# A change to a kernel

A Trainium2 kernel in raw Bass. Each change is traced through the code before it is run; then its result is given, and at the end why.

## The inputs

From the reference program:

~~~python
kernel_name = 'mk_adj_ffn_d1_adj_r2_e9e28b'
~~~

The reference program's inputs, by name, type and shape:

~~~text
x: float32 [4096, 128]
adj: int32 [4096, 4096]
L0_gnn_weight: float32 [256, 128]
L0_gnn_bias: float32 [128]
L0_ffn_Wr: float32 [128, 8]
L0_ffn_br: float32 [8]
L0_ffn_W1: float32 [8, 128, 256]
L0_ffn_b1: float32 [8, 256]
L0_ffn_W2: float32 [8, 256, 128]
L0_ffn_b2: float32 [8, 128]
L0_ffn_gamma: float32 [128]
L0_ffn_beta: float32 [128]
~~~

## The kernel

This version passes the check below.

~~~python
import math
from contextlib import ExitStack
import concourse.bass as bass
from concourse import mybir
from concourse.alu_op_type import AluOpType as ALU
F32 = mybir.dt.float32
F32R = mybir.dt.float32r
F16 = mybir.dt.float16
F8 = mybir.dt.float8e4
I32 = mybir.dt.int32
U32 = mybir.dt.uint32
ACT = mybir.ActivationFunctionType
AX = mybir.AxisListType
def gnn_moe_kernel(nc, x, adj, gnn_weight, gnn_bias, Wr, br, W1, b1, W2, b2, gamma, beta, out):
    P = 128
    Q, L = 4, 32
    N, D = x.shape
    E, _, F = W1.shape
    T = N // P
    QS = N // Q
    QP = QS // 4
    EPS = 1e-5
    CAPACITY = float(math.ceil(N * 1.25 / E))
    TOPK = 2
    NC = F // P
    HC = TOPK * NC
    TC = 4
    NF = T // TC
    FW = TC * P
    LAST = T - 1
    HALVED = T - 3
    E4, E8 = 4, 8
    SLOTS = 16
    TURNS = 8
    DW = 2 * D + 1
    FILL, WARM = 10, 21
    with ExitStack() as ctx:
        def sb(name, shape, dt=F32):
            return ctx.enter_context(nc.sbuf_tensor(name, shape, dt))
        def sem(name):
            return ctx.enter_context(nc.semaphore(name))
        adj_home = [sb(f"adj_home{s}", [P, 2, Q, QS], F8) for s in range(SLOTS // 2)]
        adj_8 = [adj_home[s // 2][:, s % 2, :, :] for s in range(SLOTS)]
        turned_home = [sb(f"turned_home{s}", [P, 2, T // E4, P, E4], F8) for s in range(TURNS // 2)]
        adj_t = [turned_home[s // 2][:, s % 2, :, :, :] for s in range(TURNS)]
        y_parts = sb("y_parts", [P, T, DW], F16)
        x_res = sb("x_res", [P, T, D])
        xs = sb("xs", [P, T, D])
        xn_hi = sb("xn_hi", [P, T * P], F32R)
        xn_lo = sb("xn_lo", [P, T * P], F32R)
        w1_hi = sb("w1_hi", [P, TOPK * F], F32R)
        w1_lo = sb("w1_lo", [P, TOPK * F], F32R)
        b1_rows = sb("b1_rows", [E * NC, P])
        b1_all = sb("b1_all", [P, E * NC])
        wg = sb("wg", [P, 2, D])
        bg_all = sb("bg_all", [P, D])
        wr = sb("wr", [P, E])
        br_all = sb("br_all", [P, E])
        gamma_all = sb("gamma_all", [P, D])
        beta_all = sb("beta_all", [P, D])
        ident = sb("ident", [P, P])
        avg = sb("avg", [P, P])
        neg_half = sb("neg_half", [P, 8])
        eps_const = sb("eps_const", [P, 2])
        ones_col = sb("ones_col", [P, 1])
        neg_one = sb("neg_one", [P, 1])
        e_const = sb("e_const", [P, TOPK])
        x_last = sb("x_last", [P, D])
        col_sum = sb("col_sum", [P, NF])
        bn6 = sb("bn6", [P, T, 6])
        mv1 = sb("mv1", [P, T, 2])
        rstd1 = sb("rstd1", [P, T])
        bn6b = sb("bn6b", [P, 2, 6])
        mv2 = sb("mv2", [P, T, 2])
        var2 = sb("var2", [P, 1])
        rstd2 = sb("rstd2", [P, T])
        rdeg = sb("rdeg", [P, 2])
        scale_16 = sb("scale_16", [P, 1], F16)
        scale_32 = sb("scale_32", [P, 2])
        (NEG_MAX_1, EXP_1, SUM_1, INV_SUM_1, WR_MEAN, CAPPED, TOP, NEG_MAX_2, EXP_2, SUM_2, INV_SUM_2, BELOW_TOP, EXP_3,
         SUM_3, INV_SUM_3, TOP_WEIGHTS, REST_SUM, WR_SUMS, WR_REST, UNREAD) = range(20)
        route = sb("route", [P, 20, E])
        top_idx = sb("top_idx", [P, 8], U32)
        b1_sel = sb("b1_sel", [P, TOPK, NC])
        b2_sel = sb("b2_sel", [P, D])
        was_8 = [adj_home[s][:, :, :, :].rearrange("p h m s -> p (h m s)").bitcast(F32) for s in range(SLOTS // 2)]
        was_turned = [turned_home[s][:, :, :, :, :].rearrange("p h b r e -> p (h b r e)").bitcast(F32) for s in range(2)]
        w2_sel = was_8[5][:, 0:HC * D].rearrange("p (k d) -> p k d", k=HC)
        hid = [[was_turned[s][:, k * FW:(k + 1) * FW] for k in range(HC)] for s in range(2)]
        w1_all = was_8[0]
        w2_all = was_8[1].rearrange("p (k d) -> p k d", k=E * NC)
        b2_all = was_8[2][:, 0:E * D]
        x_turned = [xs[:, s * TC:(s + 1) * TC, :].rearrange("p t d -> p (t d)") for s in range(2)]
        w_squared = xs[:, 2 * TC, :]
        def slots(home, n, tiles):
            return [was_8[home][:, n * FW + s * tiles * D:n * FW + (s + 1) * tiles * D]
                    .rearrange("p (t d) -> p t d", t=tiles) for s in range(2)]
        skip, ysum, centred = slots(3, 0, TC), slots(3, 2, 2), slots(3, 3, 2)
        result = [slots(4, s, 2) for s in range(2)]
        bn6c = [sb(f"bn6c{h}", [P, 2, 6]) for h in range(2)]
        mv3 = [sb(f"mv3_{h}", [P, 2, 2]) for h in range(2)]
        var3 = [sb(f"var3_{h}", [P, 2]) for h in range(2)]
        rstd3 = [sb(f"rstd3_{h}", [P, 2]) for h in range(2)]
        bank = [ctx.enter_context(nc.psum_tensor(f"bank{i}", [P, 512], F32)) for i in range(8)]
        p_agg = [bank[s][:, 0:DW] for s in range(4)]
        p_wmean, p_wsq = bank[0][:, 0:2 * D], bank[1][:, 0:D]
        p_turn = [bank[4], bank[5]]
        p_col, p_logit, p_b1 = bank[7][:, 0:1], bank[6][:, 0:E], bank[7][:, P:P + E * NC]
        p_y = [[bank[4 + 2 * s + h][:, 0:2 * P] for h in range(2)] for s in range(2)]
        def p_lin(t, part):
            g, j = t // TC, t % TC
            home = (bank[6], bank[7], bank[2], bank[3])[2 * (g % 2) + j // 2]
            c = (j % 2) * 2 * D + part * D
            return home[:, c:c + D]
        x_in = [sem(f"x_in{h}") for h in range(2)]
        wg_in = sem("wg_in")
        weights_in = sem("weights_in")
        half_in = [sem(f"half_in{k}") for k in range(2)]
        last_in = [sem(f"last_in{k}") for k in range(Q)]
        consts_set = sem("consts_set")
        w1_in = sem("w1_in")
        w2_in = sem("w2_in")
        b2_in = sem("b2_in")
        norm_in = sem("norm_in")
        adj_in = [sem(f"adj_in{s}") for s in range(SLOTS)]
        pool_step = sem("pool_step")
        wmean_done = sem("wmean_done")
        wc_done = sem("wc_done")
        wsq_done = sem("wsq_done")
        wsq_summed = sem("wsq_summed")
        wsq_max = sem("wsq_max")
        inv_rms = sem("inv_rms")
        scale_done = sem("scale_done")
        w_scaled = sem("w_scaled")
        scale_spread = sem("scale_spread")
        bn1_done = sem("bn1_done")
        stats1_done = sem("stats1_done")
        rstd1_done = sem("rstd1_done")
        xt_done = sem("xt_done")
        xt_copied = sem("xt_copied")
        lin_done = sem("lin_done")
        y_hi_done = sem("y_hi_done")
        y_lo_done = sem("y_lo_done")
        self_added = sem("self_added")
        bias_added = sem("bias_added")
        turned = sem("turned")
        agg_done = sem("agg_done")
        rdeg_done = sem("rdeg_done")
        hi_added = sem("hi_added")
        x2_done = sem("x2_done")
        bn2_done = sem("bn2_done")
        stats2_done = sem("stats2_done")
        var2_done = sem("var2_done")
        rstd2_done = sem("rstd2_done")
        norm2_done = sem("norm2_done")
        beta_added = sem("beta_added")
        xnt_done = sem("xnt_done")
        xnt_copied = sem("xnt_copied")
        xn_lo_done = sem("xn_lo_done")
        w1_ready = sem("w1_ready")
        b1_ready = sem("b1_ready")
        chain = sem("chain")
        col_summed = sem("col_summed")
        wr_scaled = sem("wr_scaled")
        b1_turned = sem("b1_turned")
        b1_kept = sem("b1_kept")
        logits_done = sem("logits_done")
        exp_asked = sem("exp_asked")
        exp_done = sem("exp_done")
        w2_ready = sem("w2_ready")
        sel_done = sem("sel_done")
        last_less_mean = sem("last_less_mean")
        weigh = sem("weigh")
        top_exp_done = sem("top_exp_done")
        hid_mm_done = sem("hid_mm_done")
        gelu_done = sem("gelu_done")
        y_mm_done = sem("y_mm_done")
        skip_done = sem("skip_done")
        ysum_done = sem("ysum_done")
        bn3_done = sem("bn3_done")
        stats3_done = sem("stats3_done")
        var3_done = sem("var3_done")
        rstd3_done = sem("rstd3_done")
        centred_done = sem("centred_done")
        result_done = sem("result_done")
        pool_result_done = sem("pool_result_done")
        scaled_3 = sem("scaled_3")
        stored = [[sem(f"stored{s}_{h}") for h in range(2)] for s in range(2)]
        x_q = x.rearrange("(q h b a e) f -> h q a b (e f)", q=Q, h=2, a=L, e=E8)
        out_t = out.rearrange("(q b a e) f -> b e q a f", q=Q, a=L, e=E8)
        adj_v = adj.rearrange("(m b c e) (q s) -> b e q c m s", m=Q, c=L, e=E8, q=Q)
        block = ctx.enter_context(nc.Block())
        def load_x(queue, h, q):
            queue.dma_start(x_res[L * q:L * q + L, h * T // 2:(h + 1) * T // 2, :], x_q[h, q]).then_inc(x_in[h], 16)
        @block.sync
        def _(sp):
            for h in range(2):
                for q in range(2):
                    load_x(sp, h, q)
            for dst, src in (
                    (bg_all[:, :], gnn_bias.partition_broadcast(P)),
                    (wr[:, :], Wr),
                    (br_all[:, :], br.partition_broadcast(P)),
                    (b1_rows[:, :], b1.rearrange("e (c f) -> (e c) f", c=NC))):
                sp.dma_start(dst, src).then_inc(weights_in, 16)
            sp.wait_ge(last_in[Q - 1], 16 * Q)
            sp.wait_ge(turned, 4 * (T - SLOTS + 4))
            sp.dma_start(w1_all.rearrange("d (e f) -> d e f", e=E), W1.rearrange("e d f -> d e f"))\
              .then_inc(w1_in, 16)
            sp.dma_start(w2_all, W2.rearrange("e (c f) d -> f (e c) d", c=NC)).then_inc(w2_in, 16)
            sp.wait_ge(turned, 4 * (T - SLOTS + 6))
            sp.dma_start(b2_all, b2.rearrange("e d -> (e d)").partition_broadcast(P)).then_inc(b2_in, 16)
            sp.dma_start(beta_all[:, :], beta.partition_broadcast(P)).then_inc(norm_in, 16)
            sp.dma_start(gamma_all[:, :], gamma.partition_broadcast(P)).then_inc(norm_in, 16)
            for p in range(2 * NF):
                s, h = p // 2 % 2, p % 2
                for t in range(2):
                    if p == 2 * NF - 3:
                        sp.wait_ge(pool_result_done, t + 1)
                    else:
                        sp.wait_ge(result_done, 2 * p + t + 1 - (2 if p > 2 * NF - 3 else 0))
                    sp.dma_start(out_t[(2 * p + t) // E8, (2 * p + t) % E8], result[s][h][:, t, :]).then_inc(stored[s][h], 16)
            for s in range(2):
                for h in range(2):
                    sp.wait_ge(stored[s][h], 16 * NF)
        @block.scalar
        def _(act):
            act.dma_start(wg[:, :, :], gnn_weight.rearrange("(h f) o -> f h o", h=2)).then_inc(wg_in, 16)
            for h in range(2):
                for q in range(2, Q):
                    load_x(act, h, q)
            def copy_xt(g):
                act.wait_ge(xt_done, g + 1)
                if g >= 2:
                    act.wait_ge(lin_done, TC * (g - 1))
                act.activation(x_turned[g % 2], p_turn[g % 2][:, :], ACT.Copy).then_inc(xt_copied, 1)
            def high_y(g):
                act.wait_ge(rstd1_done, g + 1)
                for t in range(TC * g, TC * g + TC):
                    act.wait_ge(lin_done, t // 2 * 2 + 2)
                    act.activation(y_parts[:, t, 0:D], p_lin(t, 0), ACT.Copy, scale=rstd1[:, t:t + 1])\
                       .then_inc(y_hi_done, 1)
            def keep_high(g):
                act.wait_ge(xnt_done, TC * g + TC)
                act.activation(xn_hi[:, g * FW:(g + 1) * FW], p_turn[g % 2][:, :], ACT.Copy,
                               accum_out=col_sum[:, g:g + 1]).then_inc(xnt_copied, 1)
            copy_xt(0)
            for g in range(1, NF + 1):
                if g < NF:
                    copy_xt(g)
                high_y(g - 1)
            for g in range(NF - 1):
                keep_high(g)
            act.wait_ge(exp_asked, 1)
            act.activation(route[:, EXP_1, :], p_logit, ACT.Exp, bias=route[:, NEG_MAX_1, 0:1],
                           accum_out=route[:, SUM_1, 0:1]).then_inc(exp_done, 1)
            act.wait_ge(exp_asked, 2)
            act.activation(route[:, EXP_2, :], route[:, TOP, :], ACT.Exp, bias=route[:, NEG_MAX_2, 0:1],
                           scale=route[:, INV_SUM_1, 0:1], accum_out=route[:, SUM_2, 0:1]).then_inc(exp_done, 1)
            act.activation(route[:, UNREAD, 0:1], neg_half[:, 0:1], ACT.Gelu)
            act.wait_ge(xnt_done, T)
            act.activation(xn_hi[:, (NF - 1) * FW:NF * FW], p_turn[(NF - 1) % 2][:, :], ACT.Copy).then_inc(xnt_copied, 1)
            for f in range(NF - 1):
                for k in range(HC):
                    if f == 0 and k % NC == 0:
                        act.wait_ge(b1_ready, k // NC + 1)
                    act.wait_ge(hid_mm_done, HC * f + k + 1)
                    if k == 0 and f >= 2:
                        act.wait_ge(y_mm_done, TC * f - TC)
                    act.activation(hid[f % 2][k], bank[k][:, :], ACT.Gelu,
                                   bias=b1_sel[:, k // NC, k % NC:k % NC + 1]).then_inc(gelu_done, 1)
            f = NF - 1
            act.wait_ge(y_mm_done, TC * f - TC)
            for h in range(2):
                part = slice(h * FW // 2, (h + 1) * FW // 2)
                for k in range(HC):
                    act.wait_ge(hid_mm_done, HC * f + HC * h + k + 1)
                    act.activation(hid[f % 2][k][:, part], bank[k][:, part], ACT.Gelu,
                                   bias=b1_sel[:, k // NC, k % NC:k % NC + 1]).then_inc(gelu_done, 1)
            f = NF - 2
            act.wait_ge(rstd3_done, 2 * NF - 2)
            act.wait_ge(centred_done, TC * NF - TC)
            act.wait_ge(stored[f % 2][1], f // 2 * 32)
            for t in range(2):
                act.activation(result[f % 2][1][:, t, :], centred[1][:, t, :], ACT.Copy, scale=rstd3[1][:, t:t + 1])\
                   .then_inc(scaled_3, 1)
        @block.gpsimd
        def _(pool):
            def load(i):
                s = i % SLOTS
                if i >= SLOTS:
                    pool.wait_ge(turned, 4 * (i - SLOTS) + 4)
                if i >= HALVED:
                    landings = last_in if i == LAST else (adj_in[s], half_in[i - HALVED])
                    cols = QS // len(landings)
                    for k, landed in enumerate(landings):
                        for q in (0, 2, 1, 3):
                            pool.dma_start(adj_8[s][L * q:L * q + L, :, k * cols:k * cols + cols],
                                           adj_v[i // E8, i % E8, q][:, :, k * cols:k * cols + cols]).then_inc(landed, 16)
                    return
                for q in (0, 2, 1, 3):
                    pool.dma_start(adj_8[s][L * q:L * q + L, :, :], adj_v[i // E8, i % E8, q]).then_inc(adj_in[s], 16)
            load(0)
            pool.memset(avg[:, :], 1.0 / P).then_inc(consts_set, 1)
            pool.memset(ident[:, :], 0.0).then_inc(pool_step, 1)
            pool.wait_ge(pool_step, 1)
            pool.affine_select(out=ident[:, :], in_=ident[:, :], compare_op=ALU.not_equal, fill=1.0, base=0,
                               pattern=[[-1, P]], channel_multiplier=1).then_inc(consts_set, 1)
            pool.memset(neg_half[:, :], -0.5).then_inc(consts_set, 1)
            pool.memset(eps_const[:, :], EPS).then_inc(consts_set, 1)
            pool.memset(ones_col[:, :], 1.0).then_inc(consts_set, 1)
            pool.memset(neg_one[:, :], -1.0).then_inc(weigh, 1)
            pool.memset(e_const[:, :], math.e).then_inc(weigh, 1)
            for i in range(1, 4):
                load(i)
            pool.wait_ge(consts_set, 5)
            pool.wait_ge(wsq_max, 1)
            pool.tensor_tensor(scale_32[:, 1:2], scale_32[:, 0:1], neg_half[:, 0:1], ALU.pow).then_inc(inv_rms, 1)
            def first_deviations(g):
                r = rstd1[:, TC * g:TC * g + TC]
                pool.wait_ge(stats1_done, TC * g + TC)
                pool.tensor_scalar(r, mv1[:, TC * g:TC * g + TC, 1], EPS, None, ALU.add).then_inc(pool_step, 1)
                pool.wait_ge(pool_step, 2 + g)
                pool.tensor_tensor(r, r, neg_half[:, 0:TC], ALU.pow).then_inc(rstd1_done, 1)
            for g in range(2):
                first_deviations(g)
            pool.wait_ge(scale_done, 1)
            pool.tensor_copy(y_parts[:, :, 2 * D:DW], scale_16[:, :].unsqueeze(1).broadcast_to([P, T, 1]))\
                .then_inc(scale_spread, 1)
            for g in range(2, NF):
                first_deviations(g)
                if g % 2 == 0 or g == NF - 1:
                    load(3 + (g + 1) // 2)
            pool.wait_ge(weights_in, 16 * 4)
            for g in range(NF):
                pool.wait_ge(self_added, TC * g + TC)
                pool.tensor_tensor(x_res[:, TC * g:TC * g + TC, :], x_res[:, TC * g:TC * g + TC, :],
                                   bg_all[:, :].unsqueeze(1).broadcast_to([P, TC, D]), ALU.add).then_inc(bias_added, 1)
                if g % 2 == 1:
                    load(8 + g // 2)
            def inverse_deviation(i):
                pool.wait_ge(stats2_done, i + 1)
                if i >= 1:
                    pool.wait_ge(rstd2_done, i)
                pool.tensor_tensor(var2[:, :], mv2[:, i, 1:2], eps_const[:, 0:1], ALU.add).then_inc(var2_done, 1)
                pool.wait_ge(var2_done, i + 1)
                pool.tensor_tensor(rstd2[:, i:i + 1], var2[:, :], neg_half[:, 0:1], ALU.pow).then_inc(rstd2_done, 1)
            for i in range(T):
                inverse_deviation(i)
                if i + 12 < T:
                    load(i + 12)
            def add_beta(f):
                pool.tensor_tensor(x_res[:, TC * f:TC * f + TC, :], x_res[:, TC * f:TC * f + TC, :],
                                   beta_all[:, :].unsqueeze(1).broadcast_to([P, TC, D]), ALU.add)\
                    .then_inc(beta_added, 1)
            pool.wait_ge(exp_done, 2)
            pool.wait_ge(weigh, 2)
            pool.tensor_tensor(route[:, INV_SUM_2, 0:1], route[:, SUM_2, 0:1], neg_one[:, :], ALU.pow).then_inc(weigh, 1)
            pool.wait_ge(weigh, 3)
            pool.tensor_scalar(route[:, BELOW_TOP, 0:TOPK], route[:, EXP_2, 0:TOPK], route[:, EXP_2, 0:1],
                               route[:, INV_SUM_2, 0:1], ALU.subtract, ALU.mult).then_inc(weigh, 1)
            pool.wait_ge(weigh, 4)
            pool.tensor_tensor(route[:, EXP_3, 0:TOPK], e_const[:, :], route[:, BELOW_TOP, 0:TOPK], ALU.pow)\
                .then_inc(top_exp_done, 1)
            def skips(f):
                pool.tensor_tensor(skip[f % 2], xs[:, TC * f:TC * f + TC, :],
                                   b2_sel[:, :].unsqueeze(1).broadcast_to([P, TC, D]), ALU.add)\
                    .then_inc(skip_done, 1)
            def rstds(p, h):
                pool.wait_ge(stats3_done, 2 * p + 2)
                pool.tensor_tensor(var3[h][:, :], mv3[h][:, :, 1], eps_const[:, :], ALU.add).then_inc(var3_done, 1)
                pool.wait_ge(var3_done, p + 1)
                pool.tensor_tensor(rstd3[h][:, :], var3[h][:, :], neg_half[:, 0:2], ALU.pow)\
                    .then_inc(rstd3_done, 1)
            pool.wait_ge(sel_done, 1)
            skips(0)
            pool.wait_ge(norm2_done, T)
            pool.wait_ge(norm_in, 32)
            add_beta(0)
            skips(1)
            add_beta(1)
            for f in range(NF):
                for h in range(2):
                    rstds(2 * f + h, h)
                    if f == NF - 2 and h == 1:
                        for t in range(2):
                            pool.wait_ge(scaled_3, t + 1)
                            pool.tensor_tensor(result[f % 2][h][:, t, :], result[f % 2][h][:, t, :],
                                               x_res[:, f * TC + 2 + t, :], ALU.add)\
                                .then_inc(pool_result_done, 1)
                if f + 2 < NF:
                    pool.wait_ge(ysum_done, 2 * f + 2)
                    skips(f + 2)
                    add_beta(f + 2)
        @block.vector
        def _(dve):
            def stats1(g):
                for t in range(TC * g, TC * g + TC):
                    dve.bn_stats(bn6[:, t, :], x_res[:, t, :]).then_inc(bn1_done, 1)
                for t in range(TC * g, TC * g + TC):
                    dve.wait_ge(bn1_done, t + 1)
                    dve.bn_aggr(mv1[:, t, :], bn6[:, t, :]).then_inc(stats1_done, 1)
            dve.wait_ge(wmean_done, 1)
            dve.tensor_tensor(wg[:, :, :].rearrange("p h o -> p (h o)"), wg[:, :, :].rearrange("p h o -> p (h o)"),
                              p_wmean, ALU.subtract).then_inc(wc_done, 1)
            dve.wait_ge(wc_done, 1)
            dve.tensor_tensor(w_squared, wg[:, 0, :], wg[:, 0, :], ALU.mult).then_inc(wsq_done, 1)
            dve.wait_ge(x_in[0], 16 * Q)
            stats1(0)
            dve.wait_ge(wsq_summed, 1)
            dve.reduce_max(scale_32[:, 0:1], p_wsq, AX.X).then_inc(chain, 1)
            dve.wait_ge(chain, 1)
            dve.tensor_scalar(scale_32[:, 0:1], scale_32[:, 0:1], 1e-30, None, ALU.add).then_inc(wsq_max, 1)
            stats1(1)
            dve.wait_ge(inv_rms, 1)
            dve.tensor_scalar(scale_32[:, 1:2], scale_32[:, 1:2], 312.5, 60000.0, ALU.mult, ALU.min).then_inc(chain, 1)
            dve.wait_ge(chain, 2)
            dve.tensor_scalar(scale_16[:, :], scale_32[:, 1:2], 6.2e-5, None, ALU.max).then_inc(scale_done, 1)
            dve.wait_ge(scale_done, 1)
            dve.tensor_copy(scale_32[:, 0:1], scale_16[:, :]).then_inc(chain, 1)
            dve.wait_ge(chain, 3)
            dve.tensor_scalar(wg[:, 0, :], wg[:, 0, :], scale_32[:, 0:1], None, ALU.mult).then_inc(w_scaled, 1)
            for g in range(2, NF):
                if g == NF // 2:
                    dve.wait_ge(x_in[1], 16 * Q)
                stats1(g)
            def turn_columns(i, c0, c1):
                if i >= TURNS:
                    dve.wait_ge(agg_done, i - TURNS + 1)
                for c in range(c0, c1, QP):
                    dve.transpose(
                        adj_t[i % TURNS][:, c // P:(c + QP) // P, :, :].rearrange("p w r e -> p w (r e)").bitcast(U32)
                        .rearrange("p w (m c) -> p m w c", m=Q),
                        adj_8[i % SLOTS][:, :, c:c + QP].bitcast(U32).rearrange("p m (a w) -> p m w a", w=2))\
                        .then_inc(turned, 1)
            def turn(i, k):
                if k == 0:
                    dve.wait_ge(adj_in[i % SLOTS], 16 * Q * (i // SLOTS + 1))
                elif i >= HALVED:
                    dve.wait_ge(half_in[i - HALVED], 16 * Q)
                turn_columns(i, 2 * QP * k, 2 * QP * k + 2 * QP)
            def turn_last(k):
                dve.wait_ge(last_in[k], 16 * Q)
                turn_columns(LAST, k * QP, k * QP + QP)
            def own_and_low_y(g):
                dve.wait_ge(rstd1_done, g + 1)
                for t in range(TC * g, TC * g + TC):
                    dve.wait_ge(y_hi_done, t // 2 * 2 + 2)
                    dve.scalar_tensor_tensor(y_parts[:, t, D:2 * D], p_lin(t, 0), rstd1[:, t:t + 1],
                                             y_parts[:, t, 0:D], ALU.mult, ALU.subtract).then_inc(y_lo_done, 1)
                    dve.scalar_tensor_tensor(x_res[:, t, :], p_lin(t, 1), rstd1[:, t:t + 1], x_res[:, t, :],
                                             ALU.mult, ALU.add).then_inc(self_added, 1)
            for g in range(NF):
                own_and_low_y(g)
                turn(g // 2, g % 2)
            def add_high(i):
                dve.wait_ge(agg_done, i + 1)
                dve.reciprocal(rdeg[:, i % 2:i % 2 + 1], p_agg[i % 4][:, 2 * D:DW]).then_inc(rdeg_done, 1)
                dve.wait_ge(bias_added, i // TC + 1)
                dve.wait_ge(rdeg_done, i + 1)
                dve.scalar_tensor_tensor(x_res[:, i, :], p_agg[i % 4][:, 0:D], rdeg[:, i % 2:i % 2 + 1],
                                         x_res[:, i, :], ALU.mult, ALU.add).then_inc(hi_added, 1)
            def add_low(i):
                dve.wait_ge(hi_added, i + 1)
                dve.scalar_tensor_tensor(x_res[:, i, :], p_agg[i % 4][:, D:2 * D], rdeg[:, i % 2:i % 2 + 1],
                                         x_res[:, i, :], ALU.mult, ALU.add).then_inc(x2_done, 1)
            def stats2(i):
                dve.wait_ge(x2_done, i + 1)
                if i >= 2:
                    dve.wait_ge(stats2_done, i - 1)
                dve.bn_stats(bn6b[:, i % 2, :], x_res[:, i, :]).then_inc(bn2_done, 1)
            def aggregate_stats(i):
                dve.wait_ge(bn2_done, i + 1)
                dve.bn_aggr(mv2[:, i, :], bn6b[:, i % 2, :]).then_inc(stats2_done, 1)
            def normalise(i):
                dve.wait_ge(rstd2_done, i + 1)
                dve.wait_ge(stats2_done, i + 1)
                dve.tensor_scalar(xs[:, i, :], x_res[:, i, :], mv2[:, i, 0:1], rstd2[:, i:i + 1],
                                  ALU.subtract, ALU.mult).then_inc(norm2_done, 1)
            def low_part(g):
                dve.wait_ge(xnt_copied, g + 1)
                dve.tensor_tensor(xn_lo[:, g * FW:(g + 1) * FW], p_turn[g % 2][:, :],
                                  xn_hi[:, g * FW:(g + 1) * FW].bitcast(F32), ALU.subtract).then_inc(xn_lo_done, 1)
            def finish(i):
                add_high(i)
                add_low(i)
                stats2(i)
            for i in range(2, HALVED):
                if i >= TC:
                    turn(i, 0)
                add_high(i - 2)
                if i >= TC:
                    turn(i, 1)
                add_low(i - 2)
                stats2(i - 2)
                if i >= 3:
                    normalise(i - 3)
                aggregate_stats(i - 2)
                if i == 7:
                    dve.wait_ge(b1_turned, 1)
                    dve.tensor_copy(b1_all[:, :], p_b1).then_inc(b1_kept, 1)
                if i >= 10 and i % TC == 2:
                    low_part(i // TC - 2)
                if i == 20:
                    dve.wait_ge(weights_in, 16 * 4)
                    dve.tensor_scalar(route[:, WR_MEAN, :], wr[:, :], float(P) / N, None, ALU.mult).then_inc(chain, 1)
            links = [4]
            def link(ins):
                links[0] += 1
                ins.then_inc(chain, 1)
                dve.wait_ge(chain, links[0])
            def row(i, n=E):
                return route[:, i, 0:n]
            turn(T - 3, 0)
            finish(T - 5)
            normalise(T - 6)
            aggregate_stats(T - 5)
            turn(T - 3, 1)
            finish(T - 4)
            normalise(T - 5)
            aggregate_stats(T - 4)
            low_part(NF - 3)
            turn(T - 2, 0)
            finish(T - 3)
            normalise(T - 4)
            aggregate_stats(T - 3)
            turn(T - 2, 1)
            turn_last(0)
            turn_last(1)
            finish(T - 2)
            turn_last(2)
            normalise(T - 3)
            aggregate_stats(T - 2)
            turn_last(3)
            dve.wait_ge(chain, 4)
            dve.wait_ge(xnt_copied, NF - 1)
            link(dve.reduce_sum(row(REST_SUM, 1), col_sum[:, 0:NF - 1], AX.X))
            dve.tensor_scalar(row(WR_REST), row(WR_MEAN), row(REST_SUM, 1), None, ALU.mult).then_inc(chain, 1)
            links[0] += 1
            finish(LAST)
            aggregate_stats(LAST)
            normalise(T - 2)
            dve.wait_ge(stats2_done, T)
            dve.tensor_scalar(x_last[:, :], x_res[:, LAST, :], mv2[:, LAST, 0:1], None, ALU.subtract)\
               .then_inc(last_less_mean, 1)
            dve.wait_ge(chain, links[0])
            dve.wait_ge(col_summed, 1)
            dve.scalar_tensor_tensor(row(WR_SUMS), row(WR_MEAN), p_col, row(WR_REST), ALU.mult, ALU.add).then_inc(wr_scaled, 1)
            normalise(LAST)
            dve.wait_ge(logits_done, 1)
            dve.reduce_max(row(NEG_MAX_1, 1), p_logit, AX.X, negate=True).then_inc(exp_asked, 1)
            dve.wait_ge(exp_done, 1)
            link(dve.scalar_tensor_tensor(row(CAPPED), row(SUM_1, 1).broadcast_to([P, E]), CAPACITY / N, row(EXP_1),
                                          ALU.mult, ALU.min))
            dve.max(row(TOP), row(CAPPED)).then_inc(chain, 1)
            dve.reciprocal(row(INV_SUM_1, 1), row(SUM_1, 1)).then_inc(chain, 1)
            links[0] += 2
            dve.wait_ge(chain, links[0])
            dve.max_index(top_idx[:, :], row(TOP), row(CAPPED)).then_inc(chain, 1)
            links[0] += 1
            dve.tensor_scalar(row(NEG_MAX_2, 1), row(TOP, 1), row(INV_SUM_1, 1), -1.0, ALU.mult, ALU.mult)\
               .then_inc(exp_asked, 1)
            dve.wait_ge(chain, links[0])
            dve.wait_ge(w1_in, 16)
            dve.wait_ge(b1_kept, 1)
            chosen = []
            for k in range(TOPK):
                chosen.append(dve.value_load(top_idx[0:1, k:k + 1], min_val=0, max_val=E - 1))
                dve.tensor_copy(w1_hi[:, k * F:k * F + F], w1_all[:, bass.ds(chosen[k] * F, F)]).then_inc(w1_ready, 1)
                dve.wait_ge(w1_ready, 2 * k + 1)
                dve.tensor_tensor(w1_lo[:, k * F:k * F + F], w1_all[:, bass.ds(chosen[k] * F, F)],
                                  w1_hi[:, k * F:k * F + F].bitcast(F32), ALU.subtract).then_inc(w1_ready, 1)
                dve.tensor_copy(b1_sel[:, k, :], b1_all[:, bass.ds(chosen[k] * NC, NC)]).then_inc(b1_ready, 1)
            low_part(NF - 2)
            low_part(NF - 1)
            dve.wait_ge(top_exp_done, 1)
            link(dve.reduce_sum(row(SUM_3, 1), row(EXP_3, TOPK), AX.X))
            link(dve.reciprocal(row(INV_SUM_3, 1), row(SUM_3, 1)))
            link(dve.tensor_scalar(row(TOP_WEIGHTS, TOPK), row(EXP_3, TOPK), row(INV_SUM_3, 1), None, ALU.mult))
            dve.wait_ge(w2_in, 16)
            for k in range(TOPK):
                w2 = dve.tensor_scalar(w2_sel[:, NC * k:NC * k + NC, :], w2_all[:, bass.ds(chosen[k] * NC, NC), :],
                                       route[:, TOP_WEIGHTS, k:k + 1], None, ALU.mult)
            w2.then_inc(w2_ready, 1)
            dve.wait_ge(b2_in, 16)
            link(dve.tensor_scalar(b2_sel[:, :], b2_all[:, bass.ds(chosen[0] * D, D)], route[:, TOP_WEIGHTS, 0:1], None,
                                   ALU.mult))
            dve.scalar_tensor_tensor(b2_sel[:, :], b2_all[:, bass.ds(chosen[1] * D, D)], route[:, TOP_WEIGHTS, 1:2],
                                     b2_sel[:, :], ALU.mult, ALU.add).then_inc(sel_done, 1)
            def add_up(f, h):
                dve.wait_ge(y_mm_done, f * TC + 2 * h + 2)
                dve.wait_ge(skip_done, f + 1)
                dve.tensor_tensor(ysum[h], p_y[f % 2][h].rearrange("p (t d) -> p t d", t=2),
                                  skip[f % 2][:, 2 * h:2 * h + 2, :], ALU.add).then_inc(ysum_done, 1)
            def statistics(f, h):
                dve.wait_ge(ysum_done, f * 2 + h + 1)
                for t in range(2):
                    dve.bn_stats(bn6c[h][:, t, :], ysum[h][:, t, :]).then_inc(bn3_done, 1)
            def centre(f, h):
                dve.wait_ge(stats3_done, f * 4 + 2 * h + 2)
                for t in range(2):
                    dve.scalar_tensor_tensor(centred[h][:, t, :], ysum[h][:, t, :], mv3[h][:, t, 0:1],
                                             gamma_all[:, :], ALU.subtract, ALU.mult).then_inc(centred_done, 1)
            def emit(f, h, t):
                dve.wait_ge(rstd3_done, f * 2 + h + 1)
                dve.wait_ge(centred_done, f * 4 + 2 * h + 2)
                dve.wait_ge(beta_added, f + 1)
                if f >= 2:
                    dve.wait_ge(stored[f % 2][h], f // 2 * 32)
                dve.scalar_tensor_tensor(result[f % 2][h][:, t, :], centred[h][:, t, :], rstd3[h][:, t:t + 1],
                                         x_res[:, f * TC + 2 * h + t, :], ALU.mult, ALU.add).then_inc(result_done, 1)
            dve.wait_ge(norm_in, 32)
            def aggregates(f, h):
                for t in range(2):
                    dve.bn_aggr(mv3[h][:, t, :], bn6c[h][:, t, :]).then_inc(stats3_done, 1)
            for f in range(NF):
                for h in range(2):
                    before = (f, 0) if h == 1 else (f - 1, 1)
                    near_end = (f, h) in ((NF - 1, 0), (NF - 1, 1))
                    add_up(f, h)
                    statistics(f, h)
                    if (f >= 1 or h == 1) and not near_end:
                        emit(*before, 0)
                    dve.wait_ge(bn3_done, f * 4 + 2 * h + 2)
                    if (f >= 1 or h == 1) and not near_end:
                        emit(*before, 1)
                    if (f, h) == (NF - 1, 1):
                        dve.wait_ge(pool_result_done, 2)
                    aggregates(f, h)
                    if (f, h) == (NF - 1, 1):
                        emit(f, 0, 0)
                    centre(f, h)
                    if (f, h) == (NF - 1, 1):
                        emit(f, 0, 1)
            emit(NF - 1, 1, 0)
            emit(NF - 1, 1, 1)
        @block.tensor
        def _(pe):
            pe.wait_ge(wg_in, 16)
            pe.wait_ge(consts_set, 5)
            pe.matmul(p_wmean, avg[:, :], wg[:, :, :].rearrange("p h o -> p (h o)"), start=True, stop=True)\
              .then_inc(wmean_done, 1)
            def turn_x(g):
                if g % (NF // 2) == 0:
                    pe.wait_ge(x_in[g // (NF // 2)], 16 * Q)
                if g >= 2:
                    pe.wait_ge(xt_copied, g - 1)
                for j in range(TC):
                    mm = pe.transpose(p_turn[g % 2][:, j * P:j * P + P], x_res[:, TC * g + j, :], ident[:, :])
                mm.then_inc(xt_done, 1)
            def linear(g):
                pe.wait_ge(xt_copied, g + 1)
                if g >= 2:
                    pe.wait_ge(self_added, TC * (g - 1))
                for j in range(TC):
                    t = TC * g + j
                    home = (bank[6], bank[7], bank[2], bank[3])[2 * (g % 2) + j // 2]
                    pe.matmul(home[:, (j % 2) * 2 * D:(j % 2 + 1) * 2 * D], x_turned[g % 2][:, j * P:j * P + P],
                              wg[:, :, :].rearrange("p h o -> p (h o)"), start=True, stop=True).then_inc(lin_done, 1)
            turn_x(0)
            pe.wait_ge(wsq_done, 1)
            pe.matmul(p_wsq, avg[:, :], w_squared, start=True, stop=True).then_inc(wsq_summed, 1)
            turn_x(1)
            pe.wait_ge(w_scaled, 1)
            for g in range(NF):
                linear(g)
                if g + 2 < NF:
                    turn_x(g + 2)
            def aggregate(i):
                if i >= 4:
                    pe.wait_ge(x2_done, i - 3)
                for t in range(T):
                    if t % (T // 4) == 0:
                        pe.wait_ge(turned, 4 * i + t // (T // 4) + 1)
                    mm = pe.matmul(p_agg[i % 4], adj_t[i % TURNS][:, t // E4, :, t % E4], y_parts[:, t, :],
                                   start=(t == 0), stop=(t == T - 1))
                mm.then_inc(agg_done, 1)
            def turn_xn(i):
                pe.wait_ge(norm2_done, i + 1)
                g, j = i // TC, i % TC
                if g >= 2 and j == 0:
                    pe.wait_ge(xn_lo_done, g - 1)
                pe.transpose(p_turn[g % 2][:, j * P:j * P + P], xs[:, i, :], ident[:, :]).then_inc(xnt_done, 1)
            def sum_up_last():
                for j in range(TC - 1):
                    pe.wait_ge(norm2_done, T - TC + j + 1)
                    pe.matmul(p_col, xs[:, T - TC + j, :], ones_col[:, :], start=(j == 0), stop=False)
                pe.wait_ge(last_less_mean, 1)
                pe.wait_ge(rstd2_done, T)
                pe.matmul(p_col, x_last[:, :], rstd2[:, LAST:T], start=False, stop=True).then_inc(col_summed, 1)
            def keep_busy(products):
                for i in range(products):
                    pe.matmul(bank[0][:, 0:2 * P], y_parts[:, i % T, 0:P], y_parts[:, i % T, 0:2 * P], start=True, stop=True)
            pe.wait_ge(y_lo_done, T)
            pe.wait_ge(self_added, T)
            pe.wait_ge(scale_spread, 1)
            for i in range(T):
                aggregate(i)
                if i == 1:
                    pe.wait_ge(weights_in, 16 * 4)
                    pe.transpose(p_b1, b1_rows[:, :], ident[0:E * NC, 0:E * NC]).then_inc(b1_turned, 1)
                if 4 <= i < LAST:
                    turn_xn(i - 4)
                if i == LAST - 1:
                    turn_xn(T - 5)
            turn_xn(T - 4)
            turn_xn(T - 3)
            pe.matmul(p_logit, avg[:, :], br_all[:, :], start=True, stop=False)
            keep_busy(FILL)
            turn_xn(T - 2)
            sum_up_last()
            pe.wait_ge(wr_scaled, 1)
            pe.matmul(p_logit, avg[:, :], route[:, WR_SUMS, :], start=False, stop=True).then_inc(logits_done, 1)
            turn_xn(LAST)
            keep_busy(WARM)
            def hidden(f, j):
                cols = slice(f * FW, (f + 1) * FW)
                pe.wait_ge(xn_lo_done, f + 1)
                if f == 0:
                    pe.wait_ge(w1_ready, 2 * j + 1)
                for k in range(j * NC, j * NC + NC):
                    ks = slice(k * P, k * P + P)
                    if f >= 1:
                        pe.wait_ge(gelu_done, HC * f - HC + k + 1)
                    pe.matmul(bank[k][:, :], w1_hi[:, ks], xn_hi[:, cols], start=True, stop=False)
                    pe.matmul(bank[k][:, :], w1_hi[:, ks], xn_lo[:, cols], start=False, stop=False)
                    if f >= 1:
                        pe.matmul(bank[k][:, :], w1_lo[:, ks], xn_hi[:, cols], start=False, stop=True)\
                            .then_inc(hid_mm_done, 1)
                if f == 0:
                    pe.wait_ge(w1_ready, 2 * j + 2)
                    for k in range(j * NC, j * NC + NC):
                        pe.matmul(bank[k][:, :], w1_lo[:, k * P:k * P + P], xn_hi[:, cols], start=False, stop=True)\
                            .then_inc(hid_mm_done, 1)
            def hidden_half(h):
                f, c0 = NF - 1, (NF - 1) * FW + h * FW // 2
                cols, part = slice(c0, c0 + FW // 2), slice(h * FW // 2, (h + 1) * FW // 2)
                pe.wait_ge(xn_lo_done, NF)
                for k in range(HC):
                    ks = slice(k * P, k * P + P)
                    pe.wait_ge(gelu_done, HC * f - HC + HC * h + k + 1)
                    pe.matmul(bank[k][:, part], w1_hi[:, ks], xn_hi[:, cols], start=True, stop=False)
                    pe.matmul(bank[k][:, part], w1_hi[:, ks], xn_lo[:, cols], start=False, stop=False)
                    pe.matmul(bank[k][:, part], w1_lo[:, ks], xn_hi[:, cols], start=False, stop=True)\
                        .then_inc(hid_mm_done, 1)
            def combine(f, h):
                s = f % 2
                if f >= 2:
                    pe.wait_ge(ysum_done, f * 2 + (h - 3))
                pe.wait_ge(gelu_done, HC * f + HC * (h + 1) if f == NF - 1 else HC * f + HC)
                for t in range(2 * h, 2 * h + 2):
                    for k in range(HC):
                        mm = pe.matmul(p_y[s][h][:, t % 2 * P:t % 2 * P + P], hid[s][k][:, t * P:t * P + P],
                                       w2_sel[:, k, :], start=(k == 0), stop=(k == HC - 1))
                    mm.then_inc(y_mm_done, 1)
            for j in range(TOPK):
                hidden(0, j)
            hidden(1, 0)
            hidden(1, 1)
            pe.wait_ge(w2_ready, 1)
            combine(0, 0)
            combine(0, 1)
            for f in range(1, NF - 2):
                for h in range(2):
                    hidden(f + 1, h)
                    combine(f, h)
            hidden_half(0)
            combine(NF - 2, 0)
            combine(NF - 2, 1)
            hidden_half(1)
            combine(NF - 1, 0)
            combine(NF - 1, 1)
_INS = ['x', 'adj', 'L0_gnn_weight', 'L0_gnn_bias', 'L0_ffn_Wr', 'L0_ffn_br', 'L0_ffn_W1', 'L0_ffn_b1',
        'L0_ffn_W2', 'L0_ffn_b2', 'L0_ffn_gamma', 'L0_ffn_beta']
_OUTS = [((4096, 128), 'float32')]
def kernel(**inputs):
    import numpy as _np
    import concourse.bacc as _bacc
    from concourse import mybir as _mybir
    from concourse.bass_utils import run_bass_kernel_spmd as _run
    nc = _bacc.Bacc("TRN2", target_bir_lowering=False, num_devices=1, dynamic_dma_scratch_size=8192)
    arrays, args = {}, []
    for name in _INS:
        a = _np.ascontiguousarray(inputs[name])
        arrays[f"in_{name}_dram"] = a
        args.append(nc.dram_tensor(f"in_{name}_dram", a.shape, _mybir.dt.from_np(a.dtype), kind="ExternalInput").ap())
    for i, (shape, dtype) in enumerate(_OUTS):
        dt = _mybir.dt.from_np(_np.dtype(dtype))
        args.append(nc.dram_tensor(f"out_{i}_dram", shape, dt, kind="ExternalOutput").ap())
    gnn_moe_kernel(nc, *args)
    r = _run(nc, [arrays], core_ids=[0])
    return r.results[0]["out_0_dram"]
~~~

## The check

Each version is built for the chip and then run in the instruction-level simulator with its race detector on. The run must end, and the outputs must be finite and agree with the reference within bounds. A version can fail by a data race, a semaphore race, a deadlock, NaN or inf, wrong values, a read of memory that it has not written, or a refusal by the build. The simulator fills memory that was never written with NaN and refuses most reads of bytes that still belong to an earlier tile.

## Change 1, to the kernel above

~~~diff
--- before.py
+++ after.py
@@ -55,7 +55,9 @@
         wg = sb("wg", [P, 2, D])
         bg_all = sb("bg_all", [P, D])
         wr = sb("wr", [P, E])
-        br_all = sb("br_all", [P, E])
+        bg_row = sb("bg_row", [1, D])
+        br_row = sb("br_row", [1, E])
+        ones_row = sb("ones_row", [1, P])
         gamma_all = sb("gamma_all", [P, D])
         beta_all = sb("beta_all", [P, D])
         ident = sb("ident", [P, P])
@@ -105,6 +107,7 @@
         p_agg = [bank[s][:, 0:DW] for s in range(4)]
         p_wmean, p_wsq = bank[0][:, 0:2 * D], bank[1][:, 0:D]
         p_turn = [bank[4], bank[5]]
+        p_bg = bank[0][:, 0:P]
         p_col, p_logit, p_b1 = bank[7][:, 0:1], bank[6][:, 0:E], bank[7][:, P:P + E * NC]
         p_y = [[bank[4 + 2 * s + h][:, 0:2 * P] for h in range(2)] for s in range(2)]
         def p_lin(t, part):
@@ -112,7 +115,10 @@
             home = (bank[6], bank[7], bank[2], bank[3])[2 * (g % 2) + j // 2]
             c = (j % 2) * 2 * D + part * D
             return home[:, c:c + D]
-        x_in = [sem(f"x_in{h}") for h in range(2)]
+        x_in = [sem(f"x_in{b}") for b in range(T // E8)]
+        bg_in = sem("bg_in")
+        bg_spread = sem("bg_spread")
+        bg_kept = sem("bg_kept")
         wg_in = sem("wg_in")
         weights_in = sem("weights_in")
         half_in = [sem(f"half_in{k}") for k in range(2)]
@@ -186,21 +192,20 @@
         pool_result_done = sem("pool_result_done")
         scaled_3 = sem("scaled_3")
         stored = [[sem(f"stored{s}_{h}") for h in range(2)] for s in range(2)]
-        x_q = x.rearrange("(q h b a e) f -> h q a b (e f)", q=Q, h=2, a=L, e=E8)
+        x_q = x.rearrange("(q b a e) f -> b q a (e f)", q=Q, a=L, e=E8)
         out_t = out.rearrange("(q b a e) f -> b e q a f", q=Q, a=L, e=E8)
         adj_v = adj.rearrange("(m b c e) (q s) -> b e q c m s", m=Q, c=L, e=E8, q=Q)
         block = ctx.enter_context(nc.Block())
-        def load_x(queue, h, q):
-            queue.dma_start(x_res[L * q:L * q + L, h * T // 2:(h + 1) * T // 2, :], x_q[h, q]).then_inc(x_in[h], 16)
+        def load_x(queue, b, q):
+            queue.dma_start(x_res[L * q:L * q + L, b * E8:(b + 1) * E8, :], x_q[b, q]).then_inc(x_in[b], 16)
         @block.sync
         def _(sp):
-            for h in range(2):
+            for b in range(T // E8):
                 for q in range(2):
-                    load_x(sp, h, q)
+                    load_x(sp, b, q)
             for dst, src in (
-                    (bg_all[:, :], gnn_bias.partition_broadcast(P)),
                     (wr[:, :], Wr),
-                    (br_all[:, :], br.partition_broadcast(P)),
+                    (br_row[:, :], br.unsqueeze(0)),
                     (b1_rows[:, :], b1.rearrange("e (c f) -> (e c) f", c=NC))):
                 sp.dma_start(dst, src).then_inc(weights_in, 16)
             sp.wait_ge(last_in[Q - 1], 16 * Q)
@@ -226,9 +231,12 @@
         @block.scalar
         def _(act):
             act.dma_start(wg[:, :, :], gnn_weight.rearrange("(h f) o -> f h o", h=2)).then_inc(wg_in, 16)
-            for h in range(2):
+            act.dma_start(bg_row[:, :], gnn_bias.unsqueeze(0)).then_inc(bg_in, 16)
+            for b in range(T // E8):
                 for q in range(2, Q):
-                    load_x(act, h, q)
+                    load_x(act, b, q)
+            act.wait_ge(bg_spread, 1)
+            act.activation(bg_all[:, :], p_bg, ACT.Copy).then_inc(bg_kept, 1)
             def copy_xt(g):
                 act.wait_ge(xt_done, g + 1)
                 if g >= 2:
@@ -309,11 +317,12 @@
             pool.memset(neg_half[:, :], -0.5).then_inc(consts_set, 1)
             pool.memset(eps_const[:, :], EPS).then_inc(consts_set, 1)
             pool.memset(ones_col[:, :], 1.0).then_inc(consts_set, 1)
+            pool.memset(ones_row[:, :], 1.0).then_inc(consts_set, 1)
             pool.memset(neg_one[:, :], -1.0).then_inc(weigh, 1)
             pool.memset(e_const[:, :], math.e).then_inc(weigh, 1)
             for i in range(1, 4):
                 load(i)
-            pool.wait_ge(consts_set, 5)
+            pool.wait_ge(consts_set, 6)
             pool.wait_ge(wsq_max, 1)
             pool.tensor_tensor(scale_32[:, 1:2], scale_32[:, 0:1], neg_half[:, 0:1], ALU.pow).then_inc(inv_rms, 1)
             def first_deviations(g):
@@ -331,7 +340,7 @@
                 first_deviations(g)
                 if g % 2 == 0 or g == NF - 1:
                     load(3 + (g + 1) // 2)
-            pool.wait_ge(weights_in, 16 * 4)
+            pool.wait_ge(bg_kept, 1)
             for g in range(NF):
                 pool.wait_ge(self_added, TC * g + TC)
                 pool.tensor_tensor(x_res[:, TC * g:TC * g + TC, :], x_res[:, TC * g:TC * g + TC, :],
@@ -395,6 +404,8 @@
         @block.vector
         def _(dve):
             def stats1(g):
+                if g % 2 == 0:
+                    dve.wait_ge(x_in[g // 2], 16 * Q)
                 for t in range(TC * g, TC * g + TC):
                     dve.bn_stats(bn6[:, t, :], x_res[:, t, :]).then_inc(bn1_done, 1)
                 for t in range(TC * g, TC * g + TC):
@@ -405,7 +416,6 @@
                               p_wmean, ALU.subtract).then_inc(wc_done, 1)
             dve.wait_ge(wc_done, 1)
             dve.tensor_tensor(w_squared, wg[:, 0, :], wg[:, 0, :], ALU.mult).then_inc(wsq_done, 1)
-            dve.wait_ge(x_in[0], 16 * Q)
             stats1(0)
             dve.wait_ge(wsq_summed, 1)
             dve.reduce_max(scale_32[:, 0:1], p_wsq, AX.X).then_inc(chain, 1)
@@ -421,8 +431,6 @@
             dve.wait_ge(chain, 3)
             dve.tensor_scalar(wg[:, 0, :], wg[:, 0, :], scale_32[:, 0:1], None, ALU.mult).then_inc(w_scaled, 1)
             for g in range(2, NF):
-                if g == NF // 2:
-                    dve.wait_ge(x_in[1], 16 * Q)
                 stats1(g)
             def turn_columns(i, c0, c1):
                 if i >= TURNS:
@@ -502,7 +510,7 @@
                 if i >= 10 and i % TC == 2:
                     low_part(i // TC - 2)
                 if i == 20:
-                    dve.wait_ge(weights_in, 16 * 4)
+                    dve.wait_ge(weights_in, 16 * 3)
                     dve.tensor_scalar(route[:, WR_MEAN, :], wr[:, :], float(P) / N, None, ALU.mult).then_inc(chain, 1)
             links = [4]
             def link(ins):
@@ -637,12 +645,12 @@
         @block.tensor
         def _(pe):
             pe.wait_ge(wg_in, 16)
-            pe.wait_ge(consts_set, 5)
+            pe.wait_ge(consts_set, 6)
             pe.matmul(p_wmean, avg[:, :], wg[:, :, :].rearrange("p h o -> p (h o)"), start=True, stop=True)\
               .then_inc(wmean_done, 1)
             def turn_x(g):
-                if g % (NF // 2) == 0:
-                    pe.wait_ge(x_in[g // (NF // 2)], 16 * Q)
+                if g % 2 == 0:
+                    pe.wait_ge(x_in[g // 2], 16 * Q)
                 if g >= 2:
                     pe.wait_ge(xt_copied, g - 1)
                 for j in range(TC):
@@ -661,6 +669,8 @@
             pe.wait_ge(wsq_done, 1)
             pe.matmul(p_wsq, avg[:, :], w_squared, start=True, stop=True).then_inc(wsq_summed, 1)
             turn_x(1)
+            pe.wait_ge(bg_in, 16)
+            pe.matmul(p_bg, ones_row[:, :], bg_row[:, :], start=True, stop=True).then_inc(bg_spread, 1)
             pe.wait_ge(w_scaled, 1)
             for g in range(NF):
                 linear(g)
@@ -697,7 +707,7 @@
             for i in range(T):
                 aggregate(i)
                 if i == 1:
-                    pe.wait_ge(weights_in, 16 * 4)
+                    pe.wait_ge(weights_in, 16 * 3)
                     pe.transpose(p_b1, b1_rows[:, :], ident[0:E * NC, 0:E * NC]).then_inc(b1_turned, 1)
                 if 4 <= i < LAST:
                     turn_xn(i - 4)
@@ -705,7 +715,7 @@
                     turn_xn(T - 5)
             turn_xn(T - 4)
             turn_xn(T - 3)
-            pe.matmul(p_logit, avg[:, :], br_all[:, :], start=True, stop=False)
+            pe.matmul(p_logit, ones_row[:, :], br_row[:, :], start=True, stop=False)
             keep_busy(FILL)
             turn_xn(T - 2)
             sum_up_last()
~~~

### Trace

1. Hunks in order.
 - Buffers: `br_all` goes; `bg_row` [1, D], `br_row` [1, E] and `ones_row` [1, P] come.
 - PSUM: new view `p_bg = bank[0][:, 0:P]`.
 - Semaphores: `x_in` becomes T // E8 entries; `bg_in`, `bg_spread`, `bg_kept` are new.
 - `x_q` and `load_x` index a block of 8 tiles instead of a half of 16.
 - SP: four blocks for q = 0, 1; the `bg_all` broadcast load goes; `br` goes to `br_row`.
 - ACT: loads `bg_row`, four blocks for q = 2, 3, waits on `bg_spread`, copies `p_bg` to `bg_all`.
 - Pool: one more memset on `consts_set`, wait 6; `weights_in` wait becomes `bg_kept`.
 - DVE: `x_in` waits move into `stats1`; `weights_in` wait is 48.
 - PE: `consts_set` 6, `x_in[g // 2]`, the `p_bg` matmul, `weights_in` 48, and a one-row bias matmul for `p_logit`.

2. Sizes. The output gives N = 4096 and D = 128, so T = 32 and NF = 8. `was_8[0]` holds 8192 / 4 = 2048 floats and serves as `w1_all` with E*F columns; with E = 8, F = 256, NC = 2 and HC = 4. Large buffers per partition: adj 65536, turned 32768, `y_parts` 16448, four of 16384, two w1 parts of 2048, together 184384 bytes. The small ones add under 8 KiB, and the change adds about 1 KiB. That is about 193 KB against roughly 216 KiB usable (224 KiB less the 8 KiB of `dynamic_dma_scratch_size=8192`), some 27 KB free. Semaphores rise by five to about 102.

3. Does the new `x_q` put the same rows in the same places? Old row: q*1024 + h*512 + b*256 + a*8 + e at tile 16h + 8b + e, partition 32q + a. New row: q*1024 + b*256 + a*8 + e at tile 8b + e, same partition. For b = 3 the tiles are 24 to 31 in both, and h = 1, b = 1 gives the same. The source [32, 1024] and target [32, 8, 128] have equal element counts and equal order; the earlier [32, 2, 1024] against [32, 16, 128] differed in shape likewise. The partition is dim 0 on the SBUF side.

4. Are the x waits enough? Each `x_in[b]` receives two increments from SP and two from ACT, 64 in all, and every wait is for `16 * Q` = 64. In `stats1`, g = 0 waits on `x_in[0]` and reads tiles 0 to 3; g = 1 reads 4 to 7, still block 0. g = 4 waits on `x_in[2]`, tiles 16 to 19; g = 6 waits on `x_in[3]`, and g = 7 reads 28 to 31 under it. `turn_x` runs 0, 1, 2, ... 7 with the same test. The removed waits for `x_in[0]` and `x_in[1]` on DVE are thus replaced before each first read. Each block has a semaphore of its own, so two blocks cannot fill one count.

5. `consts_set` now gets avg, ident's select, neg_half, eps_const, ones_col, ones_row: six. Both waiters ask for 6, which only all six can supply. `ones_row` is therefore written before either PE read. `weigh` is unaffected.

6. `weights_in` gets `wr`, `br_row`, `b1_rows`: 48. DVE at i == 20 and PE at i == 1 wait for 48. PE's wait at i == 1 precedes both the `b1_rows` transpose and the later read of `br_row`. Pool's removed wait guarded only `bg_all`, which no DMA writes any more. No wait for 64 on this semaphore is left that could hang.

7. Who writes `bg_all` before Pool reads it? `act.activation(bg_all[:, :], p_bg, ACT.Copy).then_inc(bg_kept, 1)`, and Pool does `pool.wait_ge(bg_kept, 1)` before its first bias addition. The copy waits on `bg_spread`, carried by the matmul itself, so on completion. That matmul waits on `bg_in` 16, fed by one DMA only.

8. Can writing `p_bg` hit a live reader of bank 0? Its previous content is `p_wmean`, columns 0 to 255, read by DVE in the instruction that increments `wc_done`; DVE then waits on it and issues `wsq_done`. PE passed `pe.wait_ge(wsq_done, 1)` before `p_wsq` and so before `p_bg`. DVE's `reduce_max` of `p_wsq`, perhaps still running, is in bank 1, another bank.

9. Can a later PE write meet ACT's read of bank 0? After `p_bg`, PE goes to `linear(0)`, behind `pe.wait_ge(xt_copied, 1)`. That increment comes from an ACT instruction after the `p_bg` copy, and ScalarE's queue is strict FIFO in the Trainium skill's TensorE page. Linear uses banks 6, 7, 2, 3 and turns use 4 and 5. Bank 0 is next written by `aggregate(0)`, which needs `y_lo_done` 32. A firmer chain exists for the whole range: `high_y` and `copy_xt` on ACT all follow the copy.

10. Does ACT's new wait make a cycle? ACT waits for `bg_spread` before `copy_xt(0)`. PE must reach `p_bg`: `wg_in`, `consts_set` 6, `turn_x(0)` with `x_in[0]`, `wsq_done`, `turn_x(1)`, `bg_in`. For g = 0 and 1 the line `if g >= 2` skips `xt_copied`, so no copy by ACT is needed. DVE reaches `wsq_done` from `wmean_done` only. ACT has issued all its loads before the wait. Pool reaches its six memsets after `load(0)` with no wait on ACT. No cycle exists. Pool's `bg_kept` wait sits after first deviations, when it has long been reachable, and nothing ACT needs for it comes from that point of Pool.

11. Are the new operands legal and equal in value? `p_bg` is [128, 128] from lhsT [1, 128] and rhs [1, 128], fp32, both starting at partition 0, output 512 bytes in one bank. Each output element is 1.0 times bias[d], so every partition holds the bias. For `p_logit`, the old sum was 128 times br/128; the new is 1.0 * br. Output [128, 8] keeps start=True over all four quadrants, so the closing `start=False` product with `avg` accumulates on all 128 partitions. `keep_busy` in between writes bank 0, `turn_xn(T - 2)` bank 5, and `sum_up_last` bank 7, none clearing bank 6. ACT reads PSUM and writes SBUF fp32, which is allowed. `br.unsqueeze(0)` and `gnn_bias.unsqueeze(0)` turn one-dimensional DRAM views into one row, matching [1, E] and [1, D].

12. Weighing. No name is left dangling: `br_all` had a single reader, now replaced. The riskiest new access is the reuse of bank 0 by `p_bg`; it is closed before by `pe.wait_ge(wsq_done, 1)` and after by `pe.wait_ge(xt_copied, g + 1)`. The possible cycle through ACT's early wait is closed by `if g >= 2`. The forecast is that the version passes.

Verdict before the run: it passes the check (chance of passing: 93 in 100).

### Result

The version passed the check. It also gave the right result on a Trainium2 chip.

## Why change 1 passed

A near version failed with a data race:

~~~text
PsumBankConflict: PSUM bank conflict (core 0): DVE READ(bank1) and the earlier PE WRITE(bank1) both use PSUM bank 1, partitions 0-31, and nothing orders them: the earlier instruction is PE instruction #11 and engine DVE is only synchronized with PE instructions through #6.
Prior Instruction I-2243 :  PE Matmult wait:S[bg_in]>=16 out=[dt.float32@bank1_set+384:[[512, 128], [1, 128]]] in=[dt.float32@bg_row_set:[[128, 1], [1, 128]], dt.float32@ones_row_set:[[128, 1], [1, 128]]] start_tensor_calc=True stop_tensor_calc=True tile_size=(32, 128) tile_position=(0, 0)  update:S[bg_spread]++1
[cut]
~~~

From that version to this one:

~~~diff
--- before.py
+++ after.py
@@ -108,5 +108,5 @@
         p_wmean, p_wsq = bank[0][:, 0:2 * D], bank[1][:, 0:D]
         p_turn = [bank[4], bank[5]]
-        p_bg = bank[1][:, 3 * P:4 * P]
+        p_bg = bank[0][:, 0:P]
         p_col, p_logit, p_b1 = bank[7][:, 0:1], bank[6][:, 0:E], bank[7][:, P:P + E * NC]
         p_y = [[bank[4 + 2 * s + h][:, 0:2 * P] for h in range(2)] for s in range(2)]
~~~

`p_bg` could most easily have broken over its bank, since PE writes it while DVE is still in its scale chain. `p_bg = bank[0][:, 0:P]` keeps it right. The last reader of bank 0 before it is the DVE subtraction of `p_wmean`, which increments `wc_done`. DVE waits for that, then increments `wsq_done`, and PE passes `pe.wait_ge(wsq_done, 1)` before `p_wsq` and so before `p_bg`. Afterwards, `pe.wait_ge(xt_copied, g + 1)` follows ACT's copy out of `p_bg`.

The near version put `p_bg` in `bank[1][:, 3 * P:4 * P]`, the bank of `p_wsq`. PE's order is one `p_wmean` product, four transposes, `p_wsq` as #6, four transposes, then `p_bg` as #11, the instruction at `bank1_set+384`. DVE waits on `wsq_summed`, which covers only through #6. The message does not print the DVE instruction; it is likely `dve.reduce_max(scale_32[:, 0:1], p_wsq, AX.X)`. No wait puts that read before #11. The columns are disjoint, but the rule, from the message and the skill's PSUM page alike, goes by bank and 32-partition quadrant. That page reports such collisions on trn2 as an error with wrong data; the near version on a chip is not run.

The trace in hindsight. The forecast was right. Step 8 decided it: it places the `p_wmean` read before `wsq_done` and sees that `reduce_max`, "perhaps still running, is in bank 1, another bank". That is the pair the near version made collide. Step 9 closes the other side with `xt_copied`. The recount gives 184384 bytes for the large buffers, 102 semaphores, six increments on `consts_set` and 48 on `weights_in`. The result settles step 10's doubt over a cycle through ACT's early wait, and step 11's over one-row operands and the `p_logit` accumulation. No step rested on left-out lines.

To carry over. When a new matmul takes free columns of a PSUM bank, list every other engine's access to that whole bank and find what orders it with the matmul: a wait by which the writing engine knows that an earlier access has finished, or one by which the other engine knows that the matmul has; disjoint columns do not help.
